# A change to a kernel

A Trainium2 kernel in raw Bass. Each change is traced through the code before it is run; then its result is given, and at the end why.

## The inputs

From the reference program:

~~~python
kernel_name = 'mk_macaron_d1_jaxref_r4_7d5bcb'
_drawn_inputs = setup_inputs
def setup_inputs(seed: int=0):
    np.random.seed(seed)
    _w = jnp.asarray
    def _L0_attn_setup():
        import jax, jax.numpy as jnp
        import numpy as np
        LOCAL_RADIUS = 127
        TOKENS_PER_BLOCK = 16
        NEG = -1000000000.0
        def _concat_3_blocks(x):
            p = jnp.pad(x, [(0, 0), (1, 1), (0, 0), (0, 0), (0, 0)])
            return jnp.concatenate([p[:, :-2], p[:, 1:-1], p[:, 2:]], axis=2)
        def _softmax_with_extra_logit(x, axis=-1):
            m = jnp.maximum(jax.lax.stop_gradient(x.max(axis, keepdims=True)), 0)
            unnorm = jnp.exp(x - m)
            denom = unnorm.sum(axis, keepdims=True) + jnp.exp(-m)
            return unnorm / denom
        key = jax.random.key(seed)
        ks = jax.random.split(key, 5)
        B, L, D, H, dh = (2, 1024, 256, 16, 64)
        return {'x': jax.random.normal(ks[0], (B, L, D), jnp.float32), 'Wq': jax.random.normal(ks[1], (D, H, dh), jnp.float32) * 0.02, 'Wk': jax.random.normal(ks[2], (D, H, dh), jnp.float32) * 0.02, 'Wv': jax.random.normal(ks[3], (D, H, dh), jnp.float32) * 0.02, 'Wo': jax.random.normal(ks[4], (H, dh, D), jnp.float32) * 0.02}
    _L0_attn_in = _L0_attn_setup()
    def _L0_ffn_setup():
        import jax, jax.numpy as jnp
        import numpy as np
        EPS = 1e-08
        def _ternary_linear(x, w):
            alpha = jnp.mean(jnp.abs(w))
            w_t = jnp.sign(w) * (jnp.abs(w) > 0.5 * alpha).astype(w.dtype)
            w_q = w + jax.lax.stop_gradient(w_t - w)
            d = x.shape[-1]
            rms = jnp.sqrt(jnp.sum(x * x, axis=-1, keepdims=True)) / jnp.sqrt(jnp.asarray(d, x.dtype))
            x_norm = x / (rms + EPS)
            return jnp.einsum('bsd,fd->bsf', x_norm, w_q)
        key = jax.random.key(seed)
        k1, k2, k3 = jax.random.split(key, 3)
        d_model, d_ff = (256, 1024)
        B, S = (4, 1024)
        x = jax.random.normal(k1, (B, S, d_model), dtype=jnp.float32)
        w_up = jax.random.normal(k2, (d_ff, d_model), dtype=jnp.float32) * 0.02
        w_down = jax.random.normal(k3, (d_model, d_ff), dtype=jnp.float32) * 0.02
        return {'x': x, 'w_up': w_up, 'w_down': w_down}
    _L0_ffn_in = _L0_ffn_setup()
    _d = {'L0_attn_x': _L0_attn_in['x'], 'L0_attn_Wq': _L0_attn_in['Wq'], 'L0_attn_Wk': _L0_attn_in['Wk'], 'L0_attn_Wv': _L0_attn_in['Wv'], 'L0_attn_Wo': _L0_attn_in['Wo'], 'L0_ffn_w_up': _L0_ffn_in['w_up'], 'L0_ffn_w_down': _L0_ffn_in['w_down']}
    _x0 = _d['L0_attn_x']
    _d['L0_attn_x'] = jax.random.normal(jax.random.fold_in(jax.random.key(seed), 1), (4, 2048, 256), dtype=_x0.dtype)
    del _x0
    return _d
def setup_inputs(seed=0):
    import zlib
    import numpy as np
    out = dict(_drawn_inputs(seed))
    spreads = {}
    factors = {'L0_attn_Wq': 2.959, 'L0_attn_Wk': 3.139}
    for name, (base, spread) in spreads.items():
        noise = np.random.default_rng([zlib.crc32(name.encode()), seed]).standard_normal(out[name].shape)
        drawn = base * np.exp(spread * noise) if base else spread * noise
        out[name] = jnp.asarray(drawn.astype(out[name].dtype))
    for name, factor in factors.items():
        out[name] = (out[name] * factor).astype(out[name].dtype)
    return out
~~~

## The kernel

This version passes the check below. Parts that the changes do not touch are left out, as marked.

~~~python
import concourse.bass as bass
import numpy as np
from concourse import mybir
from contextlib import ExitStack
F32 = mybir.dt.float32
F16 = mybir.dt.float16
BF16 = mybir.dt.bfloat16
I32 = mybir.dt.int32
U16 = mybir.dt.uint16
ALU = mybir.AluOpType
ACT = mybir.ActivationFunctionType
AX_X = mybir.AxisListType.X
# ... lines 13 to 15 left out
P = 128
D = 256
KD = D // P
FF = 1024
NF = FF // P
H, DH = 16, 64
HD = H * DH
NPAIR = H // 2
BATCH, SEQ = 4, 2048
NBLK = BATCH * SEQ // P
BLK_PER_BATCH = SEQ // P
TB = 4
TOK = TB * P
NTILE = NBLK // TB
GROUP = 16
GPB = P // GROUP
# ... lines 32 to 39 left out
class Persistent:
    def __init__(self, nc, ctx):
        def sb(name, shape, dt):
            return ctx.enter_context(nc.sbuf_tensor(name, shape, dt))
        self.x = sb("x_resident", [P, FRONT + NBLK + BEHIND, D], F32)
# ... lines 45 to 50 left out
        self.ident32 = sb("ident32", [P, P], F32)
# ... lines 52 to 60 left out
def prepare(nc, w, x_in, wq, wk, wv, wo, w_up, w_down):
    with ExitStack() as ctx:
        def sb(name, shape, dt):
            return ctx.enter_context(nc.sbuf_tensor(name, shape, dt))
        def sem(name):
            return ctx.enter_context(nc.semaphore(name))
# ... lines 67 to 80 left out
        turned = [ctx.enter_context(nc.psum_tensor(f"turned{i}", [P, 4, P], F16)) for i in range(2)]
# ... lines 82 to 92 left out
        def _(sp):
            sp.dma_start(raw_up[:], w_up.rearrange("(c p) d -> p c d", p=P)).then_inc(up_loaded, 16)
            sp.dma_start(raw_down[:], w_down.rearrange("(c p) f -> p c f", p=P)).then_inc(down_loaded, 16)
            for r, a, loaded in zip(raw, (wq, wk, wv), raw_loaded):
                sp.dma_start(r[:].rearrange("p (k n) -> p k n", k=KD),
                             a.rearrange("(k p) h e -> p k (h e)", p=P)).then_inc(loaded, 16)
            sp.dma_start(raw[3][:].rearrange("p (c n) -> p c n", c=NPAIR),
# ... lines 100 to 102 left out
            sp.dma_start(w.x[:, FRONT:FRONT + first], x_in.rearrange("b (n p) d -> p (b n) d", p=P)[:, 0:first, :]
                         ).then_inc(x_loaded, 16)
            sp.wait_ge(x_loaded, 16)
        @block.gpsimd
        def _(pool):
            for t in (w.ident32, w.ident16, w.mask):
# ... lines 109 to 111 left out
            for t in (w.ident32, w.ident16):
# ... lines 113 to 129 left out
        def _(dve):
# ... lines 131 to 136 left out
            nc.vector.memset(w.x[:, FRONT + NBLK:, :], 0.0)
# ... lines 138 to 176 left out
        def _(pe):
            pe.wait_ge(consts_ready, 5)
            for n in range(8):
# ... lines 180 to 182 left out
                for j in range(4):
                    m = (4 * n + j) % 16
                    if n < 4:
                        k, f = divmod(m, NF)
                        src = tern_up[:, f, k * P:(k + 1) * P]
                    else:
                        f, k = divmod(m, KD)
                        src = tern_down[:, k, f * P:(f + 1) * P]
                    last = nc.tensor.transpose(turned[n % 2][:, j, :], src, w.ident16[:])
                last.then_inc(turn_done, 1)
        @block.scalar
        def _(act):
            up = w.w_up[:].rearrange("p k f -> p (k f)")
            down = w.w_down[:].rearrange("p f d -> p (f d)")
            for n in range(8):
                act.wait_ge(turn_done, n + 1)
                dst = (up if n < 4 else down)[:, (n % 4) * 512:(n % 4 + 1) * 512]
                nc.scalar.activation(dst, turned[n % 2][:].rearrange("p a b -> p (a b)"),
# ... lines 201 to 205 left out
def ffn_phase(nc, w, x_in=None, out=None):
    first = x_in is not None
    tag = "a" if first else "c"
    with ExitStack() as ctx:
        def sb(name, shape, dt):
            return ctx.enter_context(nc.sbuf_tensor(f"{name}_{tag}", shape, dt))
        def psum(name, shape, dt=F32):
            return ctx.enter_context(nc.psum_tensor(f"{name}_{tag}", shape, dt))
        def sem(name):
            return ctx.enter_context(nc.semaphore(f"{name}_{tag}"))
# ... lines 216 to 242 left out
        y_ps = psum("y_ps", [P, TB, D])
# ... lines 244 to 249 left out
        turned, xhi_ready, xlo_ready = sem("turned"), sem("xhi_ready"), sem("xlo_ready")
# ... lines 251 to 272 left out
        def _(sp):
            if first:
                src = x_in.rearrange("b (n p) d -> p (b n) d", p=P)
                def load(t, b):
                    if not known(t) or t >= PRELOADED + 2:
                        sp.wait_ge(x_loaded[b], (t - b) * 8 - 16)
                        separate(sp)
                    dst = w.x[:, FRONT + t * TB:FRONT + (t + 1) * TB, :] if known(t) else w.x[:, bass.ds(t * TB + FRONT, TB), :]
                    s = src[:, t * TB:(t + 1) * TB, :] if known(t) else src[:, bass.ds(t * TB, TB), :]
                    sp.dma_start(dst, s).then_inc(x_loaded[b], 16)
                load(2, 0)
                load(3, 1)
                with sp.Fori(2, NTILE // 2) as pair:
                    load(pair * 2, 0)
                    load(pair * 2 + 1, 1)
            if out is not None:
                dst = out.rearrange("b (n p) d -> p (b n) d", p=P)
                with sp.Fori(0, NTILE) as t:
                    sp.wait_ge(y_added, t * TB + TB)
                    separate(sp)
                    sp.dma_start(dst[:, bass.ds(t * TB, TB), :],
                                 w.x[:, bass.ds(t * TB + FRONT, TB), :]).then_inc(stored, 16)
                sp.wait_ge(stored, 16 * NTILE)
# ... lines 296 to 346 left out
        def _(dve):
# ... lines 348 to 352 left out
            def normalise_begin(t, b):
# ... lines 354 to 356 left out
                for c in range(TB):
                    last = nc.vector.bn_stats(stats[:, c], blk(t, c))
                step_of(last)
                separate(dve)
                for c in range(TB):
                    last = nc.vector.bn_aggr(mv[:, c], stats[:, c])
                step_of(last)
# ... lines 364 to 367 left out
            def normalise_end(t):
                dve.wait_ge(rstd_ready, t + 1)
                step_of(nc.vector.reciprocal(in_scale[:], rms[:]))
                if not known(t) or t >= 1:
                    dve.wait_ge(turned, t * 2)
# ... lines 373 to 395 left out
            def add_output(t, pair):
                dve.wait_ge(down_done, t * TB + 2 * pair + 2)
                for c in (2 * pair, 2 * pair + 1):
                    nc.vector.scalar_tensor_tensor(out=blk(t, c), in0=y_ps[:, c], scalar=out_scale[:, c:c + 1],
                                                   in1=blk(t, c), op0=ALU.mult, op1=ALU.add).then_inc(y_added, 1)
            def second_begin(t):
                dve.wait_ge(y_added, t * TB + TB)
                separate(dve)
                for c in range(TB):
                    last = nc.vector.bn_stats(stats2[:, c], blk(t, c))
                step_of(last)
                separate(dve)
                for c in range(TB):
                    last = nc.vector.bn_aggr(mv2[:, c], stats2[:, c])
                step_of(last)
# ... lines 411 to 462 left out
            before = count["n"]
            with dve.Fori(1, NTILE // 2 - 1) as pair:
                count["base"], count["n"] = (pair - 1) * per_round + before, 0
# ... lines 466 to 468 left out
            count["base"], count["n"] = before + per_round * (NTILE // 2 - 2), 0
# ... lines 470 to 472 left out
        def _(pe):
            def turn(t):
                for k in range(KD):
                    if not known(t) or t >= 1:
                        pe.wait_ge(xlo_ready, t * 2)
                    for c in range(TB):
                        pe.wait_ge(xn_ready, t * TB + c + 1)
                        last = nc.tensor.transpose(xT_ps[:, k, c * P:(c + 1) * P], xn[:, c, k * P:(k + 1) * P],
                                                   w.ident32[:])
                    last.then_inc(turned, 1)
            def up(t, b, pair):
                if pair == 0:
                    pe.wait_ge(xlo_ready, t * 2 + 2)
                for f in (2 * pair, 2 * pair + 1):
# ... lines 487 to 489 left out
                    for k in range(KD):
                        for s in (HI, LO):
                            last = nc.tensor.matmul(h_ps[f % 2][:], w.w_up[:, k, f * P:(f + 1) * P], xt[s][b][:, k],
                                                    start=(n == 0), stop=(n == 2 * KD - 1))
                            n += 1
                    last.then_inc(up_done, 1)
            def square_sums(t):
# ... lines 497 to 499 left out
                for c in range(TB):
                    last = nc.tensor.matmul(s_ps[:, c], sqsum[:, c * P:(c + 1) * P], ones[:], start=True, stop=True)
                last.then_inc(s_done, 1)
            def down(t, b, c):
# ... lines 504 to 506 left out
                for f in range(NF):
                    if c == 0 and f % 2 == 0:
                        pe.wait_ge(hlo_ready, t * 4 + f // 2 + 1)
                    for s in (HI, LO):
                        last = nc.tensor.matmul(y_ps[:, c], hs[s][b][:, f, c * P:(c + 1) * P], w.w_down[:, f],
                                                start=(n == 0), stop=(n == 2 * NF - 1))
                        n += 1
                last.then_inc(down_done, 1)
            def side(t):
                pe.wait_ge(xn2lo_ready, t + 2)
                pe.wait_ge(g_copied, t + 1)
                for k in range(KD):
                    for c in range(TB):
                        for s in (HI, LO):
                            last = nc.tensor.matmul(g_ps[:, k, c * GPB:(c + 1) * GPB],
                                                    xn2s[s][:, c, k * P:(k + 1) * P], w.group16[:],
                                                    start=(s == HI), stop=(s == LO))
                last.then_inc(g_done, 1)
            def step(t, b):
# ... lines 526 to 539 left out
                if first and (not known(t) or t >= 2):
                    side(t - 2)
            tiles(pe, step)
        @block.scalar
        def _(act):
            def x_hi(t, b):
                for k in range(KD):
                    act.wait_ge(turned, t * 2 + k + 1)
# ... lines 548 to 559 left out
                    act.wait_ge(down_done, (t - 1) * TB)
                nc.scalar.activation(hs[HI][b][:, both], h[:, both], ACT.Copy).then_inc(hhi_ready, 1)
                if not known(t) or t >= 1:
                    act.wait_ge(half_summed if pair < 2 else sqsum_ready, t)
                nc.scalar.activation(hsq[:, :, both].rearrange("p n f -> p f n"), h[:, both], ACT.Square).then_inc(sq_done, 1)
            def step(t, b):
                if known(t) and t == 0:
                    x_hi(0, 0)
                for pair in range(4):
                    if pair == 3 and (not known(t) or t + 1 < NTILE):
                        x_hi(t + 1, 1 - b)
                    if not known(t) or t < NTILE:
                        hidden(t, b, pair)
                    if pair == 1 and first and (not known(t) or t >= 2):
                        act.wait_ge(xn2_ready, (t - 1) * TB)
                        act.wait_ge(g_done, t - 1)
# ... lines 576 to 595 stand in the diff
    U = RING * H
    ROUNDS = BLK_PER_BATCH // RING
    STATS_SLOT, NORM_SLOT = 12, 14
    SCORE_AHEAD, EXP_AHEAD, SPLIT_AHEAD, TURN_AHEAD, PV_LAG = 4, 3, 2, 1, 2
    NBUF = 4
    NPARTS = 8
    CLEARED = 1 + NBUF + NPARTS + 1 + 3
    PRE = [(XTR, 0), (K0, 0), (K1, 0), (XTR, 1), (V0, 0), (V1, 0), (K0, 1), (K1, 1), (V0, 1), (Q0, 0), (Q1, 0),
           (SV0, 0), (SK0, 0)]
    PRE_ORDER = [kind for kind, _ in PRE]
    PRE_ITEMS = len(PRE)
    with ExitStack() as ctx:
        def sb(name, shape, dt):
            return ctx.enter_context(nc.sbuf_tensor(name, shape, dt))
        def psum(name, shape, dt=F32):
            return ctx.enter_context(nc.psum_tensor(name, shape, dt))
        def sem(name):
            return ctx.enter_context(nc.semaphore(name))
# ... lines 614 to 621 left out
        kr = sb("k_parts", [P, RING + 1, 2, HD], F16)
        vr = sb("v_parts", [P, RING + 1, 2, HD], F16)
        probs = [sb(f"probs{n}", [P, 4 * P], F32) for n in range(NBUF)]
        parts_of = [sb(f"probs_split{n}", [P, 2, 4 * P], F16) for n in range(NPARTS)]
        pt = [sb(f"probsT{n}", [P, 2 * 4, P], F16) for n in range(NBUF)]
        bias = sb("minus_max", [P, 2, H], F32)
        sums = sb("prob_sums", [P, 2, H], F32)
        extra = sb("extra_logit", [P, 2, H], F32)
        denom = sb("denominator", [P, H // 2], F32)
        rden = sb("inv_denominator", [P, H // 2], F32)
        y = [sb(f"y{n}", [P, HD // 2], F32) for n in range(2)]
        yt = sb("yT_parts", [P, 2, NPAIR, P], F16)
        score_ps = [psum(f"score_ps{n}", [P, 4 * P]) for n in range(NBUF)]
        y_ps = [psum(f"y_ps{n}", [P, HD // 2]) for n in range(2)]
        item_ps = [psum(f"item_ps{n}", [P, 4 * P]) for n in range(2)]
        class Events:
            def __init__(self, name, ahead=0):
                self.sem, self.ahead = sem(name), ahead
            def wait(self, eng, n):
                eng.wait_ge(self.sem, n + 1 + self.ahead)
        scores_done = Events("scores_done", 1)
        max_done = Events("max_done")
        exp_done = Events("exp_done")
        phi_done = Events("phi_done")
        plo_done = Events("plo_done", NBUF)
        pv_done = Events("pv_done", NBUF + 1)
        turned = [sem(f"turned_back{n}") for n in range(NPARTS)]
        extra_done = Events("extra_done", 1)
        y_done = Events("y_done", 2)
        item_done = sem("item_done")
        hi_done = sem("hi_done")
        lo_done = sem("lo_done")
        var_done, rstd_done, xn_done = sem("b_var_done"), sem("b_rstd_done"), sem("b_xn_done")
        dve_step, cleared, half_set = sem("b_dve_step"), sem("b_cleared"), sem("half_set")
        y_cleared = sem("y_cleared")
        passed = sem("b_passed")
        block = ctx.enter_context(nc.Block())
        def separate(eng):
            eng.sem_inc(passed, 1)
        class At:
            def __init__(self, b, i):
# ... lines 663 to 669 stand in the diff
                self.items = self.round * (NI * RING) + (sides + PRE_ITEMS)
                self.his = self.round * ((NI - 1) * RING) + (sides + PRE_ITEMS)
                self.orders = [PLAIN] * RING
                if self.first:
                    self.orders = [FIRST_ORDER] + [PLAIN] * (RING - 1)
                if self.last:
                    self.orders = [PLAIN] * (RING - 1) + [LAST_ORDER]
            def offset(self, j, kind):
                if j < 0:
                    return PLAIN.index(kind) - NI
                return sum(len(o) for o in self.orders[:j]) + self.orders[j].index(kind)
            def item(self, j, kind):
                return self.items + self.offset(j, kind)
            def hi(self, j, kind):
                outputs = j + (kind in self.orders[j][self.orders[j].index(OUTP):]) if j >= 0 else 0
                return self.his + (self.offset(j, kind) - outputs)
# ... lines 686 to 693 stand in the diff
                banked = [n for n in range(at) if order[n] not in TURNS]
                before = sum(n >= len(prefix) for n in banked) if j >= 0 else -1
                return bank_of_item(len([k for k in PRE_ORDER if k not in TURNS]) + before), at - banked[-2]
        class End(At):
# ... lines 698 to 704 stand in the diff
            return item_ps[n % 2]
        def pre_bank(index):
            return y_ps[0] if PRE_ORDER[index] == XTR else \
                bank_of_item(sum(k not in TURNS for k in PRE_ORDER[:index]))
        def side_item(at, j, h):
            if at.first and j == 0:
                return FIRST_SIDE.get(h)
            if at.last and j == RING - 1:
                return LAST_SIDE.get(h)
# ... lines 714 to 720 stand in the diff
                return [] if at.first else [(-1, k) for _, k in finished(at, -1, H - 1)]
            return finished(at, j, h - 1) if h else finished(at, j - 1, H - 1)
        def due_late(at, u):
            return finished(at, RING - 1, H - 1) if at.last and u == U - 1 else []
        def batches(eng, body):
            with eng.Fori(0, BATCH) as b:
                body(At(b, 0), b)
                with eng.Fori(1, ROUNDS - 1) as i:
                    body(At(b, i), b)
                body(At(b, ROUNDS - 1), b)
        def place_of(at, v):
            j = v // H
            if (at.first and j == 0) or (at.last and j == RING):
                return FIRST
            if (at.last and j == RING - 1) or (at.first and j < 0) or isinstance(at, End):
                return LAST
            return INNER
        def columns(place):
            return slice(P if place == FIRST else 0, 3 * P if place == LAST else 4 * P)
        def tiles_of(at, v):
            j, place = v // H, place_of(at, v)
# ... lines 742 to 754 stand in the diff
                sp.dma_start_transpose(pt[v % NBUF][:], parts_of[v % NPARTS][:].rearrange("p s n -> p (s n)")
                                       ).then_inc(turned[v % NPARTS], 16)
            def body(at, b):
                for u in range(U):
                    turn_probs(at, u + TURN_AHEAD)
            sp.wait_ge(cleared, CLEARED)
            for n in range(NPARTS):
                sp.dma_start_transpose(pt[n % NBUF][:], parts_of[n][:].rearrange("p s n -> p (s n)")).then_inc(turned[n], 16)
                sp.wait_ge(turned[n], 16)
            for v in range(TURN_AHEAD):
                turn_probs(At(0, 0), v)
# ... lines 766 to 772 stand in the diff
            pool.wait_ge(half_set, 1)
            def inverse_deviation(n):
# ... lines 775 to 782 stand in the diff
                for u in range(U):
                    j, h = divmod(u, H)
                    split_low(at, u + SPLIT_AHEAD)
                    if h == STATS_SLOT + 1:
                        inverse_deviation(at.blocks + j + 3)
            inverse_deviation(0)
            nc.gpsimd.memset(vr[:, 2:], 0.0).then_inc(cleared, 1)
            inverse_deviation(1)
            for t in (*probs, *parts_of, yt):
                nc.gpsimd.memset(t[:], 0.0).then_inc(cleared, 1)
            nc.gpsimd.memset(sums[:], 1.0).then_inc(cleared, 1)
            nc.gpsimd.memset(bias[:], 0.0).then_inc(cleared, 1)
            nc.gpsimd.memset(extra[:], 1.0).then_inc(cleared, 1)
            inverse_deviation(2)
            pool.sem_inc(plo_done.sem, NBUF)
            start = At(0, 0)
# ... lines 799 to 802 left out
        def _(pe):
            def parts(out, left, right, tiles, n):
                for k in tiles:
                    for m, (a, b) in enumerate(((HI, HI), (HI, LO), (LO, HI))):
                        last = nc.tensor.matmul(out, left(k, a), right(k, b), start=(k == 0 and m == 0),
                                                stop=(k == n - 1 and m == 2))
                return last
            def bank_free(index, gap):
                pe.wait_ge(lo_done, index - (gap - 1))
            def project(kind, bank, source, pieces=(0, 1)):
                c = int(kind in SECOND)
                if kind not in VALUES:
                    wt = w.wqkv[1 if kind in KEYS else 0]
                    for r in range(4):
                        if r // 2 in pieces:
                            cols = slice((4 * c + r) * P, (4 * c + r + 1) * P)
                            last = parts(bank[:, r * P:(r + 1) * P], lambda k, s: wt[:, s, k, cols], source,
                                         range(KD), KD)
                else:
                    cols = slice(512 * c, 512 * c + 512)
                    last = parts(bank[:], source, lambda k, s: w.wqkv[2][:, s, k, cols], pieces, KD)
                if 1 in pieces:
                    last.then_inc(item_done, 1)
            def turn_x(bank, n):
                pe.wait_ge(xn_done, n + 1)
# ... lines 828 to 833 stand in the diff
                for r in range(4):
                    last = nc.tensor.transpose(bank[:, r * P:(r + 1) * P], y[h][:, r * P:(r + 1) * P], w.ident32[:])
                last.then_inc(item_done, 1)
            def project_out(bank, turned_y, pieces=(0, 1, 2, 3)):
                if 2 in pieces:
                    pe.wait_ge(lo_done, turned_y + 1)
                per = NPAIR // 4
                last = parts(bank[:, 0:D], lambda k, s: yt[:, s, k, :], lambda k, s: w.wo[:, s, k, :],
                             range(per * pieces[0], per * (pieces[-1] + 1)), NPAIR)
                if 3 in pieces:
                    last.then_inc(item_done, 1)
            def block_source(n):
                return lambda k, s: xt[n % 2][:, k, s, :]
            def scores(at, v):
                j, h = divmod(v, H)
                pair, place = h // 2, place_of(at, v)
                if v >= NBUF:
                    exp_done.wait(pe, at.heads + v + 1 - NBUF)
                if h == 0 and v:
                    pe.wait_ge(lo_done, at.item(j - 1, SK0 if place == FIRST else K0) + 1)
                if h == H // 2:
                    pe.wait_ge(lo_done, at.item(j, SK1) + 1 if place == FIRST else at.item(j - 1, K1) + 1)
                cols = slice(pair * P, (pair + 1) * P)
                todo, started = tiles_of(at, v), False
                while todo:
                    (t, slot), n = todo[0], 1
                    while n < len(todo) and todo[n][1] == slot + n:
                        n += 1
                    todo = todo[n:]
                    for q_part, k_part in ((HI, HI), (HI, LO), (LO, HI)):
                        ends = not todo and q_part == LO
                        even = nc.tensor.matmul(score_ps[v % NBUF][:, t * P:(t + n) * P],
                                                qs[0:DH, j % 2, q_part, cols], kr[0:DH, slot:slot + n, k_part, cols],
                                                start=not started, stop=ends, skip_group_check=True)
                        odd = nc.tensor.matmul(score_ps[v % NBUF + 1][:, t * P:(t + n) * P],
                                               qs[DH:P, j % 2, q_part, cols], kr[DH:P, slot:slot + n, k_part, cols],
                                               start=not started, stop=ends, skip_group_check=True)
                        started = True
                even.then_inc(scores_done.sem, 1)
                odd.then_inc(scores_done.sem, 1)
# ... lines 874 to 883 stand in the diff
                    last = nc.tensor.matmul(out, pt[v % NBUF][:, 4 * a + t, :],
                                            vr[:, slot, b, h * DH:(h + 1) * DH],
                                            start=(n == 0), stop=(n == len(passes) - 1))
                last.then_inc(pv_done.sem, 1)
            def side_source(b):
                return lambda k, s: w.g[:, k, s, bass.ts(b, P)]
            def block_item(at, b, j, kind, pieces):
                index = at.item(j, kind)
                bank, gap = at.place(j, kind)
                if kind == XTR:
# ... lines 894 to 900 stand in the diff
                    pe.wait_ge(lo_done, at.item(j, XTR) + 1)
# ... lines 902 to 908 stand in the diff
                    project(kind, bank, side_source(b + 1), pieces)
                elif kind in (SK1, SV1):
                    project(kind, bank, side_source(b), pieces)
                else:
                    if kind == K0 and 0 in pieces:
                        pe.wait_ge(lo_done, at.item(j, XTR) + 1)
                    project(kind, bank, block_source(j if kind in (K0, K1, V0) else j + 1), pieces)
            for index, (kind, n) in enumerate(PRE):
                if kind == XTR:
                    turn_x(y_ps[0], n)
                    continue
                earlier = [m for m in range(index) if PRE_ORDER[m] not in TURNS]
                if len(earlier) > 1:
                    bank_free(index, index - earlier[-2])
                pe.wait_ge(lo_done, PRE.index((XTR, n)) + 1)
                project(kind, pre_bank(index), side_source(0) if kind in (SK0, SV0) else block_source(n))
            def body(at, b):
                for u in range(U):
                    j, h = divmod(u, H)
                    if u % 2 == 0:
                        scores(at, u + SCORE_AHEAD)
                    side = side_item(at, j, h)
                    if side == SK1:
                        block_item(at, b, j, side, (0, 1))
                    for kind, piece in PIECES[h]:
                        if kind not in TURNS:
                            block_item(at, b, j, kind, (piece,))
                    if h == XTR_SLOT:
                        block_item(at, b, j, XTR, (0,))
                    if side in (SK0, SV0, SV1):
# ... lines 939 to 945 stand in the diff
            pe.wait_ge(lo_done, PRE_ITEMS)
            pe.sem_inc(pv_done.sem, NBUF + 1 - PV_LAG)
            pe.sem_inc(scores_done.sem, 1)
            for v in range(0, SCORE_AHEAD, 2):
                scores(At(0, 0), v)
            batches(pe, body)
            end = End()
            values(end, -2)
            values(end, -1)
            turn_y(1, end.halves - 1)
            pe.wait_ge(lo_done, end.items)
            project_out(item_ps[0], end.items)
        def destination(kind, part, xt_parity, slot):
# ... lines 959 to 964 stand in the diff
                return qs[:, slot, part, 512 * c:512 * c + 512]
            if kind in VALUES:
                return vr[:, slot, part, 512 * c:512 * c + 512]
            return yt[:, part, 4 * c:4 * c + 4, :]
# ... lines 969 to 975 stand in the diff
            return SIDE if kind in (SK0, SK1, SV0, SV1) else (j + (1 if kind == V1 else 2)) % RING
        @block.scalar
        def _(act):
            def high(kind, index, bank, xt_parity, slot, waits=()):
                act.wait_ge(item_done, index + 1)
                for s, n in waits:
                    act.wait_ge(s, n)
                dst, src = destination(kind, HI, xt_parity, slot), result(kind, bank)
                nc.scalar.activation(dst, src, ACT.Copy).then_inc(hi_done, 1)
            for index, (kind, n) in enumerate(PRE):
                waits = [(cleared, CLEARED)] if kind == SV0 else []
                high(kind, index, pre_bank(index), n % 2, SIDE if kind in (SV0, SK0) else n, waits)
            def item(at, j, kind):
                if kind == OUTP:
                    return
                waits = []
                if kind in (Q0, Q1, K0, K1, SK1):
                    waits = [(scores_done.sem, at.heads + H * j + scores_done.ahead)]
                if kind == SK0:
                    waits = [(scores_done.sem, at.heads + H * j + H // 2 + scores_done.ahead)]
                if kind == V0:
                    waits = [(pv_done.sem, at.heads + H * j + pv_done.ahead)]
                if kind == SV0:
# ... lines 999 to 1011 stand in the diff
                if h % 8 == 7:
                    eight = slice(h - 7, h + 1)
# ... lines 1014 to 1019 stand in the diff
                act.wait_ge(turned[v % NPARTS], turn_count(at, v - NPARTS))
                separate(act)
                nc.scalar.activation(parts_of[v % NPARTS][:, HI, cols], probs[v % NBUF][:, cols],
                                     ACT.Copy).then_inc(phi_done.sem, 1)
            def body(at, b):
                for u in range(U):
                    split_high(at, u + SPLIT_AHEAD)
                    exponentials(at, u + EXP_AHEAD)
                    for n, kind in due(at, u):
                        item(at, n, kind)
                    for n, kind in due_late(at, u):
                        item(at, n, kind)
            act.sem_inc(extra_done.sem, 1)
            for v in range(EXP_AHEAD):
                exponentials(At(0, 0), v)
                if v < SPLIT_AHEAD:
                    split_high(At(0, 0), v)
            batches(act, body)
            end = End()
            high(YT1, end.items, y_ps[1], 0, 0)
        @block.vector
        def _(dve):
# ... lines 1042 to 1047 left out
            def low(kind, hi_index, bank, xt_parity, slot):
                dve.wait_ge(hi_done, hi_index + 1)
                dst, hi = (destination(kind, part, xt_parity, slot) for part in (LO, HI))
                src = result(kind, bank)
                nc.vector.tensor_tensor(dst, src, hi, ALU.subtract).then_inc(lo_done, 1)
            def largest(at, v):
                j, h = divmod(v, H)
                cols = columns(place_of(at, v))
                scores_done.wait(dve, at.heads + v)
                separate(dve)
                nc.vector.tensor_tensor_reduce(out=score_ps[v % NBUF][:, cols], in0=score_ps[v % NBUF][:, cols],
                                               in1=w.mask[:, cols], scale=w.neg_qk_scale[:], scalar=0.0, op0=ALU.add,
                                               op1=ALU.min, accum_out=bias[:, j % 2, h:h + 1]).then_inc(max_done.sem, 1)
            def add_out(index, n, bank):
                dve.wait_ge(item_done, index + 1)
                nc.vector.scalar_tensor_tensor(out=w.block(n), in0=bank[:, 0:D], scalar=w.vo_scale[:],
                                               in1=w.block(n), op0=ALU.mult, op1=ALU.add).then_inc(lo_done, 1)
# ... lines 1065 to 1077 left out
            def normalise_x(n, items_before):
                dve.wait_ge(rstd_done, n + 1)
                if items_before is not None:
                    dve.wait_ge(item_done, items_before)
                nc.vector.tensor_scalar(xn[:], w.block(n), mv[:, 0:1], rstd[:], ALU.subtract,
                                        ALU.mult).then_inc(xn_done, 1)
            def denominators(at, v):
                j, h = divmod(v, H)
                eight = slice(h - 7, h + 1)
                extra_done.wait(dve, at.halves + 2 * j + half(v))
# ... lines 1088 to 1091 left out
            def normalise_y(at, v, items_before):
                step_done()
                pv_done.wait(dve, at.heads + v)
                dve.wait_ge(item_done, items_before)
                nc.vector.tensor_tensor(y[half(v)][:].rearrange("p (h e) -> p h e", h=8),
                                        y_ps[half(v)][:].rearrange("p (h e) -> p h e", h=8),
                                        rden[:].unsqueeze(2).broadcast_to([P, 8, DH]),
                                        ALU.mult).then_inc(y_done.sem, 1)
            nc.vector.memset(y_ps[1][:], 0.0).then_inc(y_cleared, 1)
            statistics(0)
            normalise_x(0, None)
            for index, (kind, n) in enumerate(PRE):
                low(kind, index, pre_bank(index), n % 2, SIDE if kind in (SV0, SK0) else n)
                if kind == XTR:
                    statistics(n + 1)
                    normalise_x(n + 1, index + 1)
            def item(at, j, kind):
                if kind == OUTP:
                    add_out(at.item(j, kind), at.blocks + j - 1, at.place(j, kind)[0])
                else:
                    low(kind, at.hi(j, kind), at.place(j, kind)[0], j % 2, ring_slot(j, kind))
            before = count["n"]
            PER_ROUND = RING * (2 + 2 * 2)
            def body(at, b):
                count["base"], count["n"] = at.round * PER_ROUND + before, 0
                for u in range(U):
                    j, h = divmod(u, H)
                    largest(at, u + SCORE_AHEAD)
                    for n, kind in due(at, u):
                        item(at, n, kind)
                    if h == STATS_SLOT:
                        moments(at.blocks + j + 3)
# ... lines 1124 to 1126 left out
                    if h == NORM_SLOT:
                        normalise_x(at.blocks + j + 3, at.item(j, XTR) + 1)
# ... lines 1129 to 1132 left out
                    if h in (3, 11):
                        normalise_y(at, u - 4, at.before(j))
                    for n, kind in due_late(at, u):
                        item(at, n, kind)
                assert count["n"] == PER_ROUND
            dve.wait_ge(cleared, CLEARED)
            dve.sem_inc(y_done.sem, 1)
# ... lines 1140 to 1142 left out
            end = End()
            count["base"], count["n"] = before + PER_ROUND * BATCH * ROUNDS, 0
            denominators(end, -1)
            invert_denominators()
            normalise_y(end, -1, end.items)
            low(YT1, end.his, y_ps[1], 0, 0)
            add_out(end.items + 1, NBLK - 1, item_ps[0])
# ... lines 1150 to 1170 left out
~~~

## The check

Each version is built for the chip and then run in the instruction-level simulator with its race detector on. The run must end, and the outputs must be finite and agree with the reference within bounds. A version can fail by a data race, a semaphore race, a deadlock, NaN or inf, wrong values, a read of memory that it has not written, or a refusal by the build. The simulator fills memory that was never written with NaN and refuses most reads of bytes that still belong to an earlier tile.

## Change 1, to the kernel above

~~~diff
--- before.py
+++ after.py
@@ -576,20 +576,24 @@
                         nc.scalar.activation(xn2s[HI][:], xn2[:], ACT.Copy).then_inc(xn2hi_ready, 1)
             tiles(act, step)
 def attention_phase(nc, w):
-    V1, Q0, XTR, Q1, K0, YT1, K1, OUTP, YT0, V0 = PLAIN = range(10)
-    SK0, SK1, SV0, SV1 = range(10, 14)
-    FIRST_ORDER = [SK1, V1, Q0, XTR, Q1, SV1, K0, YT1, K1, OUTP, YT0, V0]
-    LAST_ORDER = [V1, Q0, XTR, Q1, K0, YT1, K1, SK0, OUTP, YT0, V0, SV0]
-    PIECES = [[(V1, 0)], [(V1, 1)], [(Q0, 0)], [(Q0, 1)], [(XTR, 0), (Q1, 0)], [(Q1, 1)], [(K0, 0)], [(K0, 1), (YT1, 0)],
-              [(K1, 0)], [(K1, 1)], [(OUTP, 0)], [(OUTP, 1)], [(OUTP, 2)], [(OUTP, 3)],
+    PT1, V1, Q0, XTR, Q1, K0, YT1, K1, PT12, PT13, OUTP, YT0, V0 = PLAIN = range(13)
+    SK0, SK1, SV0, SV1 = range(13, 17)
+    FIRST_ORDER = [SK1, PT1, V1, Q0, XTR, Q1, SV1, K0, YT1, K1, PT12, PT13, OUTP, YT0, V0]
+    LAST_ORDER = [PT1, V1, Q0, XTR, Q1, K0, YT1, K1, SK0, PT12, PT13, OUTP, YT0, V0, SV0]
+    PIECES = [[(V1, 0), (PT1, 0)], [(V1, 1)], [(Q0, 0)], [(Q0, 1)], [(XTR, 0), (Q1, 0)], [(Q1, 1)], [(K0, 0)], [(K0, 1), (YT1, 0)],
+              [(K1, 0)], [(K1, 1)], [(OUTP, 0)], [(OUTP, 1), (PT12, 0)],
+              [(OUTP, 2), (PT13, 0)], [(OUTP, 3)],
               [(YT0, 0), (V0, 0)], [(V0, 1)]]
     XTR_SLOT = 4
     FIRST_SIDE = {0: SK1, 5: SV1}
     LAST_SIDE = {9: SK0, 15: SV0}
-    TURNS = (XTR, YT1, YT0)
+    BY_PE = {1: PT1, 12: PT12, 13: PT13}
+    TURNS = (XTR, YT1, YT0, PT1, PT12, PT13)
     KEYS, QUERIES, VALUES = (K0, K1, SK0, SK1), (Q0, Q1), (V0, V1, SV0, SV1)
     SECOND = (K1, Q1, V1, SK1, SV1, YT1)
-    N_PIECES = {k: 1 if k in TURNS else 4 if k == OUTP else 2 for k in range(14)}
+    N_PIECES = {k: 1 if k in TURNS else 4 if k == OUTP else 2 for k in range(17)}
+    TURNED_HEAD = {kind: h for h, kind in BY_PE.items()}
+    PROBS_TURNS = tuple(BY_PE.values())
     NI = len(PLAIN)
     RING = 4
     SIDE = RING
@@ -663,7 +667,7 @@
                 self.first, self.last = (isinstance(i, int) and i == 0), (isinstance(i, int) and i == ROUNDS - 1)
                 self.round = b * ROUNDS + i
                 self.heads = self.round * U
-                self.eights = self.round * (U // NPARTS)
+                self.splits = self.round * (RING * (H - len(BY_PE)))
                 self.halves = self.round * (2 * RING)
                 self.blocks = self.round * RING
                 sides = b * 4 + (0 if self.first else 2)
@@ -686,8 +690,10 @@
             def before(self, j):
                 return self.items + sum(len(o) for o in self.orders[:j])
             def place(self, j, kind):
+                if kind == PT12:
+                    return self.place(j, V0)
                 if kind in TURNS:
-                    return y_ps[int(kind != YT0)], None
+                    return y_ps[int(kind in (XTR, YT1))], None
                 prefix = LAST_ORDER if self.first else [*PLAIN]
                 order = [*prefix, *(k for o in self.orders for k in o)]
                 at = len(prefix) + self.offset(j, kind)
@@ -698,7 +704,7 @@
             def __init__(self):
                 self.first = self.last = False
                 self.heads, self.halves, self.blocks = NBLK * H, NBLK * 2, NBLK
-                self.eights = NBLK * H // NPARTS
+                self.splits = NBLK * (H - len(BY_PE))
                 self.items = PRE_ITEMS + 4 * BATCH + NI * NBLK
                 self.his = PRE_ITEMS + 4 * BATCH + (NI - 1) * NBLK
         def bank_of_item(n):
@@ -714,7 +720,10 @@
             return None
         def finished(at, j, h):
             side = side_item(at, j, h)
-            return [(j, k) for k, piece in PIECES[h] if piece == N_PIECES[k] - 1] + ([(j, side)] if side else [])
+            pieces = [(j, k) for k, piece in PIECES[h] if piece == N_PIECES[k] - 1]
+            if side == SK1:
+                return [(j, side), *pieces]
+            return pieces + ([(j, side)] if side else [])
         def due(at, u):
             j, h = divmod(u, H)
             if u == 0:
@@ -742,13 +751,21 @@
             tiles = [(LEFT, (j - 1) % RING), (SIDE_TILE, SIDE), (OWN, j % RING), (RIGHT, (j + 1) % RING)]
             return [(t, slot) for t, slot in tiles if (t, place) not in ((LEFT, FIRST), (RIGHT, LAST))]
         def turn_count(at, v):
-            return (at.eights + v // NPARTS + 2) * 16
+            j, h = divmod(v, H)
+            n = v % NPARTS
+            each = sum(k not in BY_PE for k in range(n, H, NPARTS))
+            return (at.blocks * each + j * each + sum(k not in BY_PE for k in range(n, h + 1, NPARTS)) + 1) * 16
+        def by_dma(at, v):
+            j, h = divmod(v, H)
+            return at.splits + j * (H - len(BY_PE)) + sum(k not in BY_PE for k in range(h))
         def half(v):
             return (v % H) // (H // 2)
         @block.sync
         def _(sp):
             def turn_probs(at, v):
-                plo_done.wait(sp, at.heads + v)
+                if v % H in BY_PE:
+                    return
+                plo_done.wait(sp, by_dma(at, v))
                 separate(sp)
                 pv_done.wait(sp, at.heads + v - NBUF)
                 separate(sp)
@@ -766,7 +783,7 @@
             batches(sp, body)
             end = End()
             for n in range(NPARTS):
-                sp.wait_ge(turned[n], turn_count(end, n if n < TURN_AHEAD else n - NPARTS))
+                sp.wait_ge(turned[n], turn_count(end, n - NPARTS))
         @block.gpsimd
         def _(pool):
             nc.gpsimd.memset(minus_half[:], -0.5).then_inc(half_set, 1)
@@ -775,8 +792,10 @@
                 pool.wait_ge(var_done, n + 1)
                 nc.gpsimd.tensor_tensor(rstd[:], var_eps[:], minus_half[:], ALU.pow).then_inc(rstd_done, 1)
             def split_low(at, v):
+                if v % H in BY_PE:
+                    return
                 cols = columns(place_of(at, v))
-                phi_done.wait(pool, at.heads + v)
+                phi_done.wait(pool, by_dma(at, v))
                 nc.gpsimd.tensor_tensor(parts_of[v % NPARTS][:, LO, cols], probs[v % NBUF][:, cols],
                                         parts_of[v % NPARTS][:, HI, cols], ALU.subtract).then_inc(plo_done.sem, 1)
             def body(at, b):
@@ -828,6 +847,12 @@
                 for k in range(KD):
                     last = nc.tensor.transpose(bank[:, k * P:(k + 1) * P], xn[:, k * P:(k + 1) * P], w.ident32[:])
                 last.then_inc(item_done, 1)
+            def turn_probs(at, v, bank):
+                exp_done.wait(pe, at.heads + v)
+                for t in range(4):
+                    last = nc.tensor.transpose(bank[:, t * P:(t + 1) * P], probs[v % NBUF][:, t * P:(t + 1) * P],
+                                               w.ident32[:])
+                last.then_inc(item_done, 1)
             def turn_y(h, e):
                 bank = y_ps[h]
                 y_done.wait(pe, e)
@@ -874,10 +899,13 @@
             def values(at, v):
                 j, h = divmod(v, H)
                 if h == 0:
-                    pe.wait_ge(lo_done, at.before(j))
+                    pe.wait_ge(lo_done, at.item(j, PT1) + 1)
                 if h == H // 2:
                     pe.wait_ge(lo_done, at.item(j, YT1) + 1)
-                pe.wait_ge(turned[v % NPARTS], turn_count(at, v))
+                if h in BY_PE:
+                    pe.wait_ge(lo_done, at.item(j, BY_PE[h]) + 1)
+                else:
+                    pe.wait_ge(turned[v % NPARTS], turn_count(at, v))
                 out = y_ps[half(v)][:, (h % 8) * DH:(h % 8 + 1) * DH]
                 passes = [(t, slot, a, b) for t, slot in tiles_of(at, v) for a, b in ((HI, HI), (HI, LO), (LO, HI))]
                 for n, (t, slot, a, b) in enumerate(passes):
@@ -894,7 +922,20 @@
                     y_done.wait(pe, at.halves + 2 * j - 1)
                     turn_x(bank, at.blocks + j + 2)
                     return
+                if kind == PT1:
+                    pe.wait_ge(lo_done, at.item(j - 1, YT0) + 1)
+                    turn_probs(at, H * j + 1, bank)
+                    return
+                if kind == PT12:
+                    pe.wait_ge(lo_done, at.item(j, PT12))
+                    turn_probs(at, H * j + 12, bank)
+                    return
+                if kind == PT13:
+                    y_done.wait(pe, at.halves + 2 * j)
+                    turn_probs(at, H * j + 13, bank)
+                    return
                 if kind == YT0:
+                    pe.wait_ge(lo_done, at.item(j, PT13) + 1)
                     turn_y(0, at.halves + 2 * j)
                     return
                 if kind == YT1:
@@ -902,7 +943,10 @@
                     turn_y(1, at.halves + 2 * j - 1)
                     return
                 if 0 in pieces:
-                    bank_free(index, gap)
+                    if kind == V0:
+                        pe.wait_ge(lo_done, at.item(j, PT12) + 1)
+                    else:
+                        bank_free(index, gap)
                 if kind == OUTP:
                     project_out(bank, at.item(j, YT1), pieces)
                 elif kind in (SK0, SV0):
@@ -939,7 +983,7 @@
                         block_item(at, b, j, side, (0, 1))
                     values(at, u - PV_LAG)
                     for kind, piece in PIECES[h]:
-                        if kind in (YT0, YT1):
+                        if kind in (YT0, YT1, *PROBS_TURNS):
                             block_item(at, b, j, kind, (piece,))
             pe.wait_ge(cleared, CLEARED)
             pe.wait_ge(y_cleared, 1)
@@ -959,6 +1003,8 @@
             c = int(kind in SECOND)
             if kind == XTR:
                 return xt[xt_parity][:, :, part, :]
+            if kind in PROBS_TURNS:
+                return pt[TURNED_HEAD[kind] % NBUF][:, 4 * part:4 * part + 4, :]
             if kind in KEYS:
                 return kr[:, slot, part, 512 * c:512 * c + 512]
             if kind in QUERIES:
@@ -969,7 +1015,7 @@
         def result(kind, bank):
             if kind == XTR:
                 return bank[:, 0:KD * P].rearrange("p (k n) -> p k n", k=KD)
-            return bank[:].rearrange("p (c n) -> p c n", c=4) if kind in (YT0, YT1) else bank[:]
+            return bank[:].rearrange("p (c n) -> p c n", c=4) if kind in (YT0, YT1, *PROBS_TURNS) else bank[:]
         def ring_slot(j, kind):
             if kind in QUERIES:
                 return (j + 1) % 2
@@ -999,13 +1045,19 @@
                     waits = [(pv_done.sem, at.heads + (H * j + H // 2) + pv_done.ahead)]
                 if kind == SV1:
                     waits = [(pv_done.sem, at.heads + pv_done.ahead)]
+                if kind in PROBS_TURNS:
+                    waits = [(pv_done.sem, at.heads + H * j + TURNED_HEAD[kind] - NBUF + 1 + pv_done.ahead)]
                 high(kind, at.item(j, kind), at.place(j, kind)[0], j % 2, ring_slot(j, kind), waits)
             def exponentials(at, v):
                 j, h = divmod(v, H)
                 max_done.wait(act, at.heads + v)
                 cols = columns(place_of(at, v))
                 separate(act)
-                plo_done.wait(act, at.heads + v - NBUF)
+                j_before, h_before = divmod(v - NBUF, H)
+                if h_before in BY_PE:
+                    act.wait_ge(item_done, at.item(j_before, BY_PE[h_before]) + 1)
+                else:
+                    plo_done.wait(act, by_dma(at, v - NBUF))
                 separate(act)
                 nc.scalar.activation(probs[v % NBUF][:, cols], score_ps[v % NBUF][:, cols], ACT.Exp, bias=bias[:, j % 2, h:h + 1],
                                      scale=-1.0, accum_out=sums[:, j % 2, h:h + 1]).then_inc(exp_done.sem, 1)
@@ -1014,6 +1066,8 @@
                     nc.scalar.activation(extra[:, j % 2, eight], bias[:, j % 2, eight],
                                          ACT.Exp).then_inc(extra_done.sem, 1)
             def split_high(at, v):
+                if v % H in BY_PE:
+                    return
                 cols = columns(place_of(at, v))
                 exp_done.wait(act, at.heads + v)
                 separate(act)
~~~

### Trace

1. The diff, in order.
 - Tables: three new turn items PT1, PT12, PT13; NI becomes 13; item orders, `PIECES`, `TURNS`, `BY_PE`.
 - `At`/`End`: `eights` becomes `splits` (13 DMA heads per block).
 - `place`: PT1 and PT13 go to `y_ps[0]`, PT12 to V0's item bank.
 - `finished`: SK1 comes first.
 - `turn_count`, `by_dma`: counts without heads 1, 12, 13.
 - SP: skips those heads; the closing wait on `turned[n]` becomes `turn_count(end, n - NPARTS)`.
 - Pool and ACT: split skipped for those heads.
 - PE: `turn_probs`, new waits in `values` and `block_item`.
 - ACT/DVE: `pt` as a destination; new waits in `item` and `exponentials`.

2. Item order on PE. PT1 is issued in slot 0 after `values`, and V1 ends in slot 1. SK1 is issued at the head of slot 0, giving SK1, PT1, V1. PT12 ends in slot 11, PT13 in 12, OUTP in 13, YT0 in 14, V0 in 15. SK0 ends in slot 9, before PT12. These match the three orders. `finished` gives ACT and DVE the same order: slot 0 yields `[SK1, PT1]`. OUTP still has no high part, and `hi` subtracts it only from OUTP onward, so PT12 and PT13 count correctly.

3. Does PT1 overwrite `y_ps[0]` while YT0 is being read? It waits `at.item(j - 1, YT0) + 1`. In an inner block this is items-1, past YT0. At the start of batch 1 the previous block ended YT0, V0, SV0, so items-1 means V0 is also finished; DVE does that in `due_late` at u=63, needing no later PE work. In the first block it asks 12 of 13 preliminary items. `values` for h=0 then waits `at.item(j, PT1) + 1`, which also covers V0 of the previous block. Ordered.

4. PT13 reuses `y_ps[0]` in slot 12. It waits `y_done.wait(pe, at.halves + 2 * j)`, raw value 3 in block 0: one initial increment, half 1 at h=3, half 0 at h=11. So head 7's sums have been read. DVE at u=11 needs scores 15 (PE u=10) and values 7 (PE u=9), both earlier than slot 12. YT0 then waits for PT13's low part, done by DVE at u=13. No cycle.

5. PT12 uses V0's bank, last held by K1, or by SK0 in a closing block. `pe.wait_ge(lo_done, at.item(j, PT12))` requires every earlier item, so both are read. V0 waits `PT12 + 1` before its first matmul. OUTP accumulates in the other item bank. Bank parity is unaffected because the new kinds are in `TURNS`.

6. `pt` reuse. ACT's PT1 wait in block 0 is raw 1-4+1+5 = 3, meaning head -3 is finished, and the initial increment of 3 meets it. PT12 asks 14, and `values(8)` makes the count 8+6 = 14. DVE's low part waits `hi_done`. PE reads `pt` only after `lo_done`. SP's next DMA into that slot keeps `pv_done.wait(sp, at.heads + v - NBUF)`. These accesses are ordered.

7. `probs` reuse. At v=16, `exponentials` finds h_before 12 and waits the PT12 item, issued by PE at u=11; that needs exponential 12, made by ACT at u=9. At startup v=0 asks item_done 13-5+1 = 9 and v=1 asks 10, both met. These two no longer wait for the pool's initial `plo_done`; the SV0 wait `(cleared, CLEARED)` on ACT already orders the memsets. Unused columns at batch edges hold cleared or earlier finite data, and `tiles_of` skips them.

8. Operands: the fp32 transposes use fp32 PSUM and `ident32`, as `turn_y` does. The low subtract has one PSUM input and an SBUF f16 input. `4 * part + t` matches `pt[..., 4 * a + t, :]`.

9. `turn_count` by hand. Head -2 at the start: n=6, each=2, so -2+2+1 = 1, target 16; the startup transpose provides it. Head 9 in block 0: 0+1+1 = 2, target 32. Before splitting head 9, ACT asks the count for head 1: 0+0+1, target 16, the startup transpose again. Head 4 of block 0 asks for head -4: -1+1+1 = 1. Right.

10. Does SP's closing wait still cover every DMA? `turn_probs(at, u + TURN_AHEAD)` runs in the final round with u=63, so v=64. Its h is 0, not in `BY_PE`, so a DMA is issued reading `parts_of[0]`, writing `pt[0]` and incrementing `turned[0]`. Pool and ACT feed it, since their lookahead of 2 covers v=64. Total on `turned[0]`: 1 startup + 2×64 + 1 extra = 130 transposes, 2080.

11. The new wait for n=0 is `turn_count(end, -8)`: j=-1, h=8, each=2, so 64×2-2+2+1 = 129, target 2064. The old line used v=0 and asked 64×2+0+2 = 130, target 2080. The last transpose is no longer waited for.

12. Could another wait close it? `values(end, -2)` and `values(end, -1)` wait `turned[6]` and `turned[7]`. ACT's final split is v=64, and it asks only for head 56. No value call uses head 64. Waiting for `turned[7]` does not finish a later DMA: the Trainium skill's DMA page says completion is not FIFO per issuing engine and that the ordering available is the full completion semaphore.

13. The phase's buffers and semaphores sit in a `with ExitStack()`, so their bytes and numbers are free for the following FFN phase. Its `hs`, `hsq` and similar tiles can land on `parts_of[0]` or `pt[0]`, with nothing ordering them after the DMA. The increment to the released `turned[0]` is equally loose. Exact addresses and the block's exit code are not printed. In time the DMA likely lands before head 63's output is finished, so values would survive.

14. The main loop's new accesses close. The dropped final wait leaves a DMA in flight unordered with later reuse of its SBUF, certain in the dependency order though benign in time. The forecast is a data race first, with a semaphore race on reused `turned[0]` as second choice; a pass remains possible if the block's exit waits for DMAs.

Verdict before the run: it fails with a data race (chance of passing: 27 in 100).

### Result

The version failed with a data race.

~~~text
RaceCondition: Single-core race (core 0)
WRITE(h_squared_c) without proper synchronization with prior op READ(probs_split0) that updates turned_back0 to 2080, but this WRITE only waited on turned_back0 >= 2064. The prior op is SDMA packets on HWDGE queue of SP (qSPDynamicHW) engines 0,1,2,3,4,5,6,7,8,9,10,11,12,13,14,15 (#861 on engine 0).
Prior Instruction I-4044 :  SP DmaTransposeAnt out=[dt.float16@probsT0_set:[[1024, 128], [128, 8], [1, 128]]] in=[dt.float16@probs_split0_set:[[1024, 128], [1, 1024]]] tile_src_rows=16 tile_src_cols=128  update:S[turned_back0]+=16
Current Instruction I-19857 : ACT Activation out=[dt.float32@h_squared_c_set:[[4608, 128], [1, 2], [9, 512]]] in=[dt.float32@h_c_set:[[4096, 128], [1, 1024]], 0, 1, 0] func=ActivationFunctionType.Square  update:S[sq_done_c]++1
~~~

## Trying a fix

Steps 10 and 11 found it: the message's prior side, `turned_back0` to 2080, is step 10's lookahead DMA, and 2064 is step 11's shortened closing wait; the `h_squared_c` write is step 13's reuse. SP must again count head 64 for slots below `TURN_AHEAD`.

~~~diff
--- before.py
+++ after.py
@@ -784,5 +784,5 @@
             end = End()
             for n in range(NPARTS):
-                sp.wait_ge(turned[n], turn_count(end, n - NPARTS))
+                sp.wait_ge(turned[n], turn_count(end, n if n < TURN_AHEAD else n - NPARTS))
         @block.gpsimd
         def _(pool):
~~~

For n=0 the wait becomes (64×2 + 0 + 1 + 1)×16 = 2080, exactly the issued total, so it cannot deadlock and covers the last transpose before the next phase. The other slots keep their totals: slots 1, 4 and 5 reach 65 transposes, the rest 129. The remaining risk is a race or wrong values hidden behind this report; the late position of the reported write, in phase c, makes an earlier race unlikely. Chance of passing: 91 in 100.

The patched version passed the check.

The patched version passed, which confirms that SP's restored wait of 2080 closes the reported race, and no second fault showed behind it; it was not run on a chip. The patch cures the fault: SP again waits for the last transpose. It restores one expression and keeps the rest of the change, as heads 1, 12 and 13 still turn on PE.

## Why change 1 failed

The rule is on the Trainium skill's DMA page: only the full completion increment shows that a DMA has finished. Before the change, the `n if n < TURN_AHEAD` case made SP's closing wait count the lookahead head as well, so the buffers were released after its transpose.

On a chip the ordering is really missing, but the extra transpose's result is never used and it starts long before the FFN write, so harm is unclear (not run).

The trace in hindsight. The forecast of a data race was right. Steps 10 to 12 decided it, and they hold: the extra DMA, the shortened target, and no other closing wait.

Step 13 rested on unprinted addresses and exit code. The result settles both for this check: the later tile does overlap `probs_split0`, and nothing the checker recognises orders the write after the transpose.

To carry over. When a lookahead loop issues DMAs past the last used item, and a change touches its closing wait or the count that the wait uses, recount each semaphore's total increments against the final target before the buffers are released.
